# A change to a kernel

A Trainium2 kernel in raw Bass. Each change is traced through the code before it is run; then its result is given, and at the end why.

## The inputs

The reference program's inputs, by name, type and shape:

~~~text
x: float32 [2, 512, 128]
ctx_1024: float32 [2, 77, 128]
g_xattn: float32 [4]
g_ffn: float32 [4]
L0_xattn_Wq: float32 [128, 128]
L0_xattn_Wk: float32 [128, 128]
L0_xattn_Wv: float32 [128, 128]
L0_xattn_Wp: float32 [128, 128]
L0_xattn_focusing_factor: float32 []
L0_ffn_norm_weight: float32 [128]
L0_ffn_router_weight: float32 [16, 128]
L0_ffn_router_bias: float32 [16]
L0_ffn_fc1_weight: float32 [16, 512, 128]
L0_ffn_fc1_bias: float32 [16, 512]
L0_ffn_fc2_weight: float32 [16, 128, 512]
L0_ffn_fc2_bias: float32 [16, 128]
L1_xattn_Wq: float32 [128, 128]
L1_xattn_Wk: float32 [128, 128]
L1_xattn_Wv: float32 [128, 128]
L1_xattn_Wo: float32 [128, 128]
L1_xattn_pre_g: float32 [128]
L1_xattn_pre_b: float32 [128]
L1_xattn_ln_g: float32 [128]
L1_xattn_ln_b: float32 [128]
L1_ffn_Wq: float32 [128, 128]
L1_ffn_bq: float32 [128]
L1_ffn_Wk: float32 [128, 128]
L1_ffn_bk: float32 [128]
L1_ffn_Wv: float32 [128, 128]
L1_ffn_bv: float32 [128]
L1_ffn_Wo: float32 [128, 128]
L1_ffn_bo: float32 [128]
L1_ffn_Wg: float32 [128, 8]
L1_ffn_bg: float32 [8]
L1_ffn_W1: float32 [8, 128, 512]
L1_ffn_b1: float32 [8, 512]
L1_ffn_W2: float32 [8, 512, 128]
L1_ffn_b2: float32 [8, 128]
L1_ffn_g1: float32 [128]
L1_ffn_be1: float32 [128]
L1_ffn_g2: float32 [128]
L1_ffn_be2: float32 [128]
L2_xattn_W_q: float32 [128, 128]
L2_xattn_W_k: float32 [128, 128]
L2_xattn_W_v: float32 [128, 128]
L2_xattn_W_o: float32 [128, 128]
L2_xattn_b_o: float32 [128]
L2_ffn_router_w: float32 [128, 9]
L2_ffn_router_b: float32 [9]
L2_ffn_w1: float32 [8, 128, 512]
L2_ffn_w2: float32 [8, 512, 128]
L3_xattn_ln_gamma: float32 [128]
L3_xattn_ln_beta: float32 [128]
L3_xattn_w_q: float32 [128, 1024]
L3_xattn_w_kv: float32 [128, 2048]
L3_xattn_w_out: float32 [1024, 128]
L3_xattn_b_out: float32 [128]
L3_xattn_gate: float32 [1]
L3_ffn_w_router: float32 [128, 8]
L3_ffn_w1: float32 [8, 128, 512]
L3_ffn_b1: float32 [8, 512]
L3_ffn_w2: float32 [8, 512, 128]
L3_ffn_b2: float32 [8, 128]
~~~

## The kernel

This version passes the check below. Parts that the changes do not touch are left out, as marked.

~~~python
from contextlib import ExitStack
import numpy as np
import concourse.bass as bass
from concourse import mybir
F32 = mybir.dt.float32
BF16 = mybir.dt.bfloat16
U32 = mybir.dt.uint32
ALU = mybir.AluOpType
ACT = mybir.ActivationFunctionType
AX = mybir.AxisListType
P = 128
D = 128
B = 2
N = 512
T = B * N
NT = T // P
HT = NT // B
C = 77
F = 512
FC = F // P
SLOTS = 64
E0 = 16
E = 8
# ... lines 24 to 29 left out
UW = UB * P
# ... lines 31 to 34 left out
FULLS = 9
HALVES = 6
HALF = P // 2
BLOCKS = FULLS + HALVES // 2
ALL = B * BLOCKS
SETS = FULLS + HALVES
ALL_SETS = B * SETS
GROUPS = BLOCKS // 4
PAST_E = BLOCKS - E
LAST = 5
# ... lines 45 to 114 left out
def build(nc, wpack, rpack, cpack, ones_in, ctx_rows, x_in, up0, up, b_l0, b2_l1, b2_l3, scratch, rows, out):
    with ExitStack() as ctx:
# ... lines 117 to 119 left out
        def sem(name):
            if name not in sems:
                sems[name] = ctx.enter_context(nc.semaphore(name))
            return sems[name]
# ... lines 124 to 128 left out
        B2 = sb("B2", [E, 2, D])
# ... lines 130 to 147 left out
        GM = sb("GM", [P, NT, 16])
        GR = sb("GR", [P, NT, 16])
        GC = sb("GC", [P, NT, 16])
# ... lines 151 to 162 left out
        PS = ctx.enter_context(nc.psum_tensor("PS", [P, 8, 512], F32))
# ... lines 164 to 166 left out
        def r(name, rows=P):
            at, n = R_AT[name]
            return Rt[0:rows, at:at + n]
        def c(name, rows=P):
# ... lines 171 to 174 left out
        def big(rows, cols, dt=F32):
# ... lines 176 to 183 left out
        FALL = [big(P, FW) for _ in range(2)]
        FPARTS = ((C, 0, B * D), (P, B * D, B * D + N), (P, B * D + N, FW))
        FT = [[a[0:rows, lo:hi] for a in FALL] for rows, lo, hi in FPARTS]
        FR = [big(P, FW, BF16).rearrange("p (a f) -> p a f", f=D) for _ in range(4)]
# ... lines 188 to 192 left out
        LG, LW, ONESR = (big(P, T // 4) for _ in range(3))
        OVER, EVEN, OVERC, EVENC = (big(P, T // 4) for _ in range(4))
# ... lines 195 to 206 left out
        def cross_buffers(at, tiles_at, k, heads, chunks):
            units = heads // 8
            big_at[0] = at
            vt = [big(P, B * units * UW).rearrange("p (b u w) -> p b u w", b=B, u=units) for _ in range(2 if k == 3 else 1)]
            raw = [big(P, chunks * B * C).rearrange("p (c b k) -> p c b k", c=chunks, b=B) for _ in range(2)]
# ... lines 212 to 218 left out
            sc = [big(P, UW) for _ in range(4)]
            pt = [big(P, UW) for _ in range(3)]
            x = dict(vt=vt, raw=raw, kt=kt, vw=vw, sc=sc, pt=pt)
# ... lines 222 to 226 left out
        CROSS = {1: cross_buffers(16592, 0, 1, 8, 1), 2: cross_buffers(FC * N * 2, 0, 2, 16, 1),
# ... lines 228 to 233 left out
        PIE = [RINGW[:, j, 0:512].bitcast(BF16) for j in range(6)]
        PR = [a[:, n * N:(n + 1) * N] for a in (YT[:, :], flat_acc) for n in (0, 1)] + [big(P, N) for _ in range(4)]
# ... lines 236 to 245 left out
        XT = [big(P, FC * P) for _ in range(2)]
        HBLK = [big(P, FC * P).rearrange("p (c s) -> p c s", c=FC) for _ in range(2)]
        YS = [YT[:, n * D:(n + 1) * D] for n in range(4)] + [w(f"L0_W{n}T") for n in "qkvp"]
        XS1 = big_from(7000, P, BLOCKS * D).rearrange("p (n d) -> p n d", n=BLOCKS)
# ... lines 250 to 257 left out
        def rows_in(k, lo, hi):
            if k == 1:
                return XS1[:, lo:hi, :]
            return Y[:, lo:hi, :] if hi <= E else XS2[:, lo - E:hi - E, :]
        class Route:
            def __init__(self, b):
# ... lines 264 to 268 left out
                self.count, self.upto, self.ones = a[:, 28:44], a[:, 44:61], a[:, 62:78]
                self.limit, self.jump, self.over, self.most = a[:, 78:86], a[:, 86:94], a[:, 94:102], a[:, 102:103]
                self.filled = TMP[:, 0:4 * E].rearrange("p (e m) -> p e m", e=E)
                self.passed = TMP[:, 32:32 + 2 * E * SETS].rearrange("p (n e) -> p n e", n=SETS)
# ... lines 273 to 289 left out
        def bc(ap, n, axis):
            a = ap.unsqueeze(axis)
            shape = list(a.shape)
            shape[axis] = n
            return a.to_broadcast(shape)
        def half(b):
            return slice(HT * b, HT * b + HT)
        def cols(b):
            return slice(N * b, N * b + N)
        ROUTE = [Route(b) for b in range(B)]
        TRI, ONES16 = c("tri").bitcast(BF16), c("ones16").bitcast(BF16)
        ROUTE_AT = 15
        def group_of(g):
            return range(4 * (g % GROUPS), 4 * (g % GROUPS) + 4)
        def sets_of(i):
            return [i] if i < FULLS else [FULLS + 2 * (i - FULLS) + j for j in range(2)]
        def expert_sets(n):
            return [ALL_SETS * (n // ALL) + SETS * (n % ALL // BLOCKS) + j for j in sets_of(n % BLOCKS)]
        def block_of(u):
            i = u % SETS
            return BLOCKS * (u // SETS) + (i if i < FULLS else FULLS + (i - FULLS) // 2)
        def direct(k, b):
            return k > 1 or b == 1
        def routed(k):
            return E + 1 if k == 2 else E
        def route(k, b):
            return B * (k - 1) + b
        ROUTER = {1: "L1f_Wg", 2: "L2f_router", 3: "L3f_router"}
        GATED = {1: 0, 3: B}
        TURN_AT, LOGITS_AT, RANK_AT = {1: 1, 2: 0, 3: 0}, {1: 2, 2: 1, 3: 1}, {1: 4, 2: 4, 3: 4}
# ... lines 320 to 329 stand in the diff
        APPLY_STEP, BIAS_STEP = {2: 6, 3: 6}, 10
        def turn_at(k, g):
            return 0 if (k, g) == (1, 1) else TURNED_AT[g]
        def placed(k, b):
# ... lines 334 to 363 left out
            def do(self, ins):
                ins.then_inc(self.s, 1)
                self.n += 1
                self.eng.wait_ge(self.s, self.n)
# ... lines 368 to 382 left out
        def _(sp):
# ... lines 384 to 394 left out
            def load_experts(lo, hi):
                for n in range(lo, hi):
# ... lines 397 to 403 left out
            def spill(b, which):
                blocks = scratch[which].rearrange("(i j p) t -> i j p t", i=3, j=3)
                for n in range(3):
# ... lines 407 to 409 left out
                    src = PIE[3 * which + n][:, cols(b)].unsqueeze(1).to_broadcast([P, 3, N])
                    sp.dma_start(to[:, :, cols(b)].rearrange("r p t -> p r t"), src).then_inc(sem(f"spilled{b}_{which}"), 16)
            def stack(b, which, heads, signal):
                rows = scratch[which].rearrange("(r h) t -> r h t", h=16)
                for lo, hi in ((0, 64), (64, 72)):
                    sp.dma_start((QS, KS)[which][lo:hi, heads, cols(b)], rows[lo:hi, heads, cols(b)]).then_inc(sem(signal), 16)
# ... lines 416 to 436 left out
            def load_set(u):
# ... lines 438 to 440 left out
                chosen = ROUTE[b].expert_int[0:1, i:i + 1]
                src = up[sp.value_load(chosen, min_val=0, max_val=E - 1) + E * (k - 1)]
                if u >= RING:
                    sp.wait_ge(sem("block_out"), block_of(u - RING) + 1)
                else:
# ... lines 446 to 482 stand in the diff
                        ahead = u + 1
                if k < 3:
                    sp.wait_ge(sem("returned1"), 16 * HT * k)
                    sp.wait_ge(sem("returned1_late"), 16 * HT * k)
                    for u in range(ALL_SETS * k, ALL_SETS * k + RING):
                        load_set(u)
            for b in range(B):
                sp.wait_ge(sem("x_final"), b + 1)
                sp.dma_start(out[:, half(b), :], X[:, half(b), :]).then_inc(sem("stored"), 16)
            sp.wait_ge(sem("stored"), 16 * B)
        @block.gpsimd
        def _(pool):
# ... lines 495 to 500 left out
            def ln(b, double=False, shift=False):
                norms[0] += 1
                pool.wait_ge(sem("ln_var"), norms[0])
                f, var = RS[:, half(b), 0], MV[:, half(b), 1]
# ... lines 505 to 509 left out
                if shift:
                    st.do(ins)
                    ins = nc.gpsimd.tensor_tensor(SHIFT[:, half(b)], LESS[:, half(b)], f, ALU.mult)
# ... lines 513 to 527 left out
            def cross_clear(k):
                for vt in CROSS[k]["vt"]:
                    st.do(nc.gpsimd.memset(vt, 0.0))
            def cross_setup(k, heads, chunks, between=None):
                x = CROSS[k]
                for ch in range(chunks):
# ... lines 534 to 537 left out
                    for b in range(B):
                        if k < 3:
                            nc.gpsimd.tensor_tensor(x["kt"][:, b, hs, :], bc(x["raw"][0][:, ch, b, :], n, 1), bc(mask, C, 2), ALU.mult)
                        units = [(hs.start // 8, hs)] if n == 2 else [(u, slice(8 * u, 8 * u + 8)) for u in range(heads // 8)]
                        for u, part in units:
                            m = part.stop - part.start
                            at = (part.start - 8 * u) * C
                            dst = x["vt"][ch % len(x["vt"])][:, b, u, at:at + m * C].rearrange("p (h k) -> p h k", h=m)
                            ins = nc.gpsimd.tensor_tensor(dst, bc(x["raw"][1][:, ch, b, :], m, 1),
                                                          bc(mask[:, part.start - hs.start:part.stop - hs.start], C, 2), ALU.mult)
# ... lines 548 to 550 left out
            def cross_units(k, heads):
                x = CROSS[k]
                if k == 1:
                    ln(1, True)
                for u in range(NT * heads // 8):
# ... lines 556 to 559 left out
                    if k > 1 and u < OWN_NORMS:
                        continue
                    pool.wait_ge(sem("x_sum_ready"), UNITS0[k] + u + 1)
                    s = x["sc"][u % 4][:, 0:UK].rearrange("p (h k) -> p h k", h=8)
                    nc.gpsimd.tensor_tensor(s, s, bc(REC[:, u % 4, :], C, 2), ALU.mult).then_inc(sem("x_p_normed"), 1)
# ... lines 565 to 568 left out
            def pads(k):
                for n, s in enumerate(CROSS[k]["sc"]):
                    ins = nc.gpsimd.memset(s[:, UK:UW], 0.0)
                ins.then_inc(sem("pads_ready"), 1)
            def dispatch(k, b, t):
# ... lines 574 to 579 stand in the diff
                    dispatch(k, 0, t)
                    if t == 2:
                        ln(1)
# ... lines 583 to 590 stand in the diff
                for n in range(end - STORES, end):
                    pool.wait_ge(sem(f"block_stored{n % STORES}"), 16 * (n // STORES + 1))
            def bring(k, b):
                slots = ROUTE[b].slot_int
                if (k, b) == (3, 1):
                    pool.wait_ge(sem("near_known"), 1)
                    slots = ROUTE[b].near_int
# ... lines 598 to 602 left out
            cross_clear(1)
# ... lines 604 to 630 left out
                st.do(nc.gpsimd.tensor_tensor(MLEFT[:, :, :], m[:, :, :], MPB[:, :, 0, :], ALU.subtract))
                st.do(nc.gpsimd.tensor_copy(MPB[:, :, 1, :], MLEFT[:, :, :]))
                st.do(nc.gpsimd.tensor_tensor(MLEFT[:, :, :], MLEFT[:, :, :], MPB[:, :, 1, :], ALU.subtract))
                nc.gpsimd.tensor_copy(MPB[:, :, 2, :], MLEFT[:, :, :]).then_inc(sem("max_pieces"), 1)
            pool.wait_ge(sem("rows_filled"), 16 * B)
# ... lines 636 to 661 stand in the diff
        @block.scalar
        def _(act):
            st = Steps(act, sem("act_step"))
            inputs_ready(act)
            nc.scalar.activation(IDB[:, :], ident, ACT.Copy).then_inc(sem("idb_ready"), 1)
# ... lines 667 to 670 left out
            def transposed(b, dst, scale=None, bias=None, bank=None):
                turns[0] += 1
                act.wait_ge(sem("tp_done"), turns[0])
                src = PS[:, 6 + b if bank is None else bank, :]
                if scale is None:
                    ins = nc.scalar.activation(dst[:, cols(b)], src, ACT.Copy)
                else:
                    ins = nc.scalar.activation(dst[:, cols(b)], src, ACT.Identity, bias=bias, scale=scale)
                ins.then_inc(sem("tr_ready"), 1)
            def cross_raw(k, r, chunks, banks=(6, 7)):
                x = CROSS[k]
                lo, hi = 3 * r, min(3 * r + 3, chunks)
                act.wait_ge(sem("x_kv_done"), (k - 1) + r + 1)
                for i in range(2):
                    src = PS[:, banks[i], 0:(hi - lo) * B * C].rearrange("p (c b k) -> p c b k", c=hi - lo, b=B)
                    ins = nc.scalar.activation(x["raw"][i][:, lo:hi, :, :], src, ACT.Copy)
                ins.then_inc(sem("x_kv_raw"), 1)
            def cross_scored(k, r, scale):
                x = CROSS[k]
                act.wait_ge(sem("x_scored_done"), SCORED0[k] + r + 1)
                kt = x["kt"].rearrange("p b h k -> p (b h k)")
                for i in range(2):
                    if k == 2:
                        lo, hi = 462 * (2 * r + i), min(462 * (2 * r + i) + 462, B * 16 * C)
                        ins = nc.scalar.activation(kt[:, lo:hi], PS[:, 6 + i, 0:hi - lo], ACT.Copy, scale=scale)
                        continue
                    lo, n = 3 * r, min(3, 8 - 3 * r)
                    src = PS[:, 6 + i, 0:n * B * C].rearrange("p (h b k) -> p h b k", h=n, b=B)
                    turned_keys = x["kt"].rearrange("p b (h i) k -> p i h b k", i=2)
                    ins = nc.scalar.activation(turned_keys[:, i, lo:lo + n, :, :], src, ACT.Copy, scale=scale)
                ins.then_inc(sem("x_scored_ready"), 1)
            def cross_vw(k, n, units):
                x = CROSS[k]
# ... lines 704 to 708 left out
            def cross_tiles(k, heads, chunks, scale, turn_in):
                x = CROSS[k]
# ... lines 711 to 722 left out
                for s in range(units + 3):
# ... lines 724 to 735 left out
                    if s >= 3:
# ... lines 737 to 739 left out
                        for n, (lo, hi) in enumerate(((0, 3), (3, 5))):
                            act.wait_ge(sem("x_p_turned"), 2 * UNITS0[k] + 2 * u + n + 1)
                            nc.scalar.activation(x["pt"][u % 3][:, lo * P:hi * P], PS[:, 4 + n, 0:(hi - lo) * P], ACT.Copy)\
# ... lines 743 to 755 left out
            def half_exp(k, b):
                act.wait_ge(sem("router_shifted"), 1 + route(k, b) + 1)
                n = routed(k)
                nc.scalar.activation(GM[:, half(b), 0:n], GL[:, half(b), 0:n], ACT.Exp).then_inc(sem("router_exp"), 1)
# ... lines 760 to 840 left out
            def blocks(k, func):
                base = ALL * (k - 1)
                def rows_out(g):
                    act.wait_ge(sem("rows_turned"), B * GROUPS * (k - 1) + g + 1)
                    nc.scalar.activation(XT[g % 2], PS[:, 0, :], ACT.Copy).then_inc(sem("rows_turned_ready"), 1)
                def placed_out(b):
                    act.wait_ge(sem("half_placed"), placed(k, b) + 1)
                    to = XT[GROUPS * b % 2]
                    nc.scalar.activation(to[:, 0:2 * P], PS[:, 0, 0:2 * P], ACT.Copy).then_inc(sem("half_ready"), 1)
                    act.wait_ge(sem("rows_turned"), B * GROUPS * (k - 1) + GROUPS * b + 1)
# ... lines 851 to 855 left out
                for n in range(ALL):
# ... lines 857 to 878 left out
                    if k in GATED and n - 1 in COMB_AT[k]:
                        b = COMB_AT[k].index(n - 1)
                        act.wait_ge(sem("comb_turned"), GATED[k] + b + 1)
                        nc.scalar.activation(COMBT[0:E, cols(b)], PS[0:E, 5, :], ACT.Copy).then_inc(sem("combt_ready"), 1)
# ... lines 883 to 889 left out
            for b in range(B):
                transposed(b, YT)
                act.wait_ge(sem("l1_wo"), b + 1)
                nc.scalar.activation(ACC[:, half(b), :], tiles(b), ACT.Gelu).then_inc(sem("l1_wo_gelu"), 1)
            transposed(0, HTR)
            for b in range(B):
                clear = VS[:, half(b), :, :].rearrange("p t h d -> p t (h d)")
                nc.scalar.activation(clear, bc(c("cos"), HT, 1), ACT.Copy, scale=0.0).then_inc(sem("v_cleared"), 1)
# ... lines 898 to 912 left out
            for g in range(8):
                for i in range(16):
                    idx = 16 * g + i
                    act.wait_ge(sem("scores"), idx + 1)
# ... lines 917 to 939 left out
        def _(dve):
# ... lines 941 to 970 left out
            def count_larger(val, n, order, between=None):
                R, S, even, odd = FR
                blocks_of, heads = val.shape[1] // D, D // n
                vt = val.rearrange("p (a f) -> p a f", f=D)
# ... lines 975 to 1022 left out
            def focus_abs(fi, src, rows, groups):
                t1, t2 = (a.rearrange("p (g d) -> p g d", g=groups) for a in FT[fi])
                dve.wait_ge(sem("focus_less"), fi + 1)
                v.tensor_tensor(t2, src, t1, ALU.max).then_inc(sem("focus_abs"), 1)
# ... lines 1027 to 1040 left out
            def keep(fi, dst):
                rows, lo, hi = FPARTS[fi]
# ... lines 1043 to 1065 left out
            for b in range(B):
                keep(1 + b, QF[:, half(b), :]).then_inc(sem("qf_ready"), 1)
# ... lines 1068 to 1076 left out
            for b in range(B):
# ... lines 1078 to 1082 left out
                v.tensor_tensor(Y[:, half(b), :].rearrange("p t (i h) -> p t i h", i=8),
                                y[:, :, 0:D].rearrange("p t (i h) -> p t i h", i=8), bc(z, 8, 2), ALU.mult)\
# ... lines 1085 to 1094 left out
            def router(k, n, src):
                gl = GL[:, :, 0:n]
                st.do(v.tensor_copy(GL.rearrange("p (q h) e -> p q h e", h=2), src))
                st.do(v.tensor_reduce(G1[:, :], gl, AX.X, ALU.max))
                v.tensor_tensor(gl, gl, bc(G1[:, :], n, 2), ALU.subtract).then_inc(sem("router_shifted"), 1)
# ... lines 1100 to 1103 left out
                st.do(v.tensor_tensor(GR[:, :, 0:n], GM[:, :, 0:n], bc(G1[:, :], n, 2), ALU.mult))
# ... lines 1105 to 1108 left out
            src = LG
            for n in range(SLOTS // 8):
                top = TOP[:, 8 * n:8 * n + 8]
                st.do(v.max(top, src))
                if n < SLOTS // 8 - 1:
                    st.do(v.match_replace(LW, top, src, NEG))
                src = LW
# ... lines 1116 to 1149 left out
            for t in range(NT):
                slots = c("iota").bitcast(BF16).rearrange("p (s j) -> p s j", j=2)
                v.tensor_tensor(S0[:, t, :].rearrange("p (e s j) -> p e s j", e=E0, j=2), bc(slots, E0, 1),
                                bc(twice[:, t], SLOTS // 2, 2), ALU.is_equal).then_inc(sem("slots_ready"), 1)
# ... lines 1154 to 1159 left out
            st.do(v.tensor_tensor(GS[:, :, :], GS[:, :, :], bc(G2[:, :], E0, 2), ALU.mult))
# ... lines 1161 to 1182 left out
            def attended_bias(k, b):
                bias = r({2: "L2_bo", 3: "b_out"}[k])
                st.do(v.tensor_tensor(X[:, half(b), :], X[:, half(b), :], bc(bias, HT, 1), ALU.add))
            def cross_tiles(k, heads, tail, before):
                x = CROSS[k]
                per = heads // 8
                units = NT * per
                for s in range(units + 6):
# ... lines 1191 to 1197 left out
                    if s < units:
# ... lines 1199 to 1208 left out
                        v.tensor_tensor(a[:, 0], raw[:, 0], bc(ntop[:, 0], C, 2), ALU.add).then_inc(sem("x_s_shifted"), 1)
                        st.settle("x_s_shifted")
                    if 1 <= s <= units:
# ... lines 1212 to 1219 left out
                        if k > 1 and u < OWN_NORMS:
                            dve.wait_ge(sem("x_sum_ready"), UNITS0[k] + u + 1)
                            v.tensor_tensor(a, a, bc(REC[:, u % 4, :], C, 2), ALU.mult).then_inc(sem("x_p_normed"), 1)
# ... lines 1223 to 1232 left out
                        dve.wait_ge(sem("xh_ready"), {2: 12, 3: 16}[k])
                        attended_bias(k, 1)
                    if k > 1 and s == ROUTE_AT:
                        route_shift(k, 0)
# ... lines 1237 to 1243 stand in the diff
                            place_rows(0, t)
                    if k > 1 and s == units + 5:
                        ln_stats(1, X)
                        st.counted("xh_ready", B)
                        next_apply(1)
                        route_gates(k, 0)
            def route_bank(k, b):
                return 1 if (k, b) == (1, 0) else 5 if k > 1 and b else 6
            def route_shift(k, b):
                n = routed(k)
                gl, top = GL[:, half(b), 0:n], G1[:, half(b)]
                dve.wait_ge(sem("logits_done"), route(k, b) + 1)
                src = PS[:, route_bank(k, b), 0:HT * 16].rearrange("p (t e) -> p t e", t=HT)[:, :, 0:n]
                if k < 3:
                    st.do(v.tensor_tensor(gl, src, bc({1: r("bg"), 2: r("L2_router_b")}[k], HT, 1), ALU.add))
                    src = gl
                st.do(v.tensor_reduce(top, src, AX.X, ALU.max))
                v.tensor_tensor(gl, src, bc(top, n, 2), ALU.subtract).then_inc(sem("router_shifted"), 1)
                st.settle("router_shifted")
            def route_picks(k, b):
                ro, n = ROUTE[b], routed(k)
                gc, gm, gr = (a[:, half(b), 0:n] for a in (GC, GM, GR))
                order = c(f"order{n}")
                v.memset(ro.upto[:, 0:1], 0.0)
                st.do(v.memset(ro.ones, 1.0))
                dve.wait_ge(sem("router_exp"), 1 + route(k, b) + 1)
                left = gm
                for i in range(2):
                    hot = ro.hot[:, i, :, 0:n]
                    st.do(v.tensor_reduce(ro.gate[i], left, AX.X, ALU.max))
                    st.do(v.tensor_tensor(gc, left, bc(ro.gate[i], n, 2), ALU.is_equal))
                    st.do(v.scalar_tensor_tensor(out=gc, in0=bc(order, HT, 1), scalar=1.0, in1=gc, op0=ALU.add, op1=ALU.mult))
                    st.do(v.tensor_reduce(ro.key, gc, AX.X, ALU.max))
                    st.do(v.tensor_tensor(hot, gc, bc(ro.key, n, 2), ALU.is_equal))
                    if i == 0:
                        st.do(v.scalar_tensor_tensor(out=gr, in0=hot, scalar=-4.0, in1=gm, op0=ALU.mult, op1=ALU.add))
                        left = gr
                v.tensor_tensor(ro.both, ro.hot[:, 0, :, 0:E], ro.hot[:, 1, :, 0:E], ALU.add).then_inc(sem("picked"), 1)
                st.settle("picked")
                if k == 2:
                    st.do(v.tensor_copy(GC[:, half(b), E:E + 1], c("spare").unsqueeze(2)))
            def route_gates(k, b):
                ro, n = ROUTE[b], routed(k)
                gc, gm, scale = GC[:, half(b), 0:n], GM[:, half(b), 0:n], G2[:, half(b)]
                if k == 1:
                    st.do(v.tensor_tensor(scale, ro.gate[0], ro.gate[1], ALU.add))
                else:
                    st.do(v.tensor_reduce(scale, gm, AX.X, ALU.add))
                st.do(v.reciprocal(scale, scale))
                for i in range(2):
                    st.do(v.tensor_tensor(ro.gate[i], ro.gate[i], scale, ALU.mult))
                if k in GATED:
# ... lines 1296 to 1308 stand in the diff
                v.tensor_scalar(ro.limit, fulls, float(P), None, ALU.mult)
                st.do(v.scalar_tensor_tensor(out=ro.count[:, E:2 * E], in0=fulls, scalar=float(P), in1=total, op0=ALU.mult, op1=ALU.is_lt))
                st.do(v.tensor_tensor_scan(upto[:, 1:], ro.ones, ro.count, 0.0, ALU.mult, ALU.add))
# ... lines 1312 to 1319 stand in the diff
                own = TMP2[:, 2 * HT * (E + 1) * b:2 * HT * (E + 1) * b + 2 * HT * n].rearrange("p (i t e) -> p i t e", i=2, t=HT)
                st.do(v.tensor_tensor(own, ro.hot[:, :, :, 0:n], bc(table, 2, 1), ALU.mult))
# ... lines 1322 to 1327 stand in the diff
                st.do(v.tensor_tensor(ro.expert, ro.expert, ro.wrapped, ALU.add))
                v.tensor_scalar(ro.expert_int, ro.expert, float(E - 1), None, ALU.min).then_inc(sem("experts_known"), 1)
                st.settle("experts_known")
            def place_near(b):
                ro = ROUTE[b]
                away = ro.away.rearrange("p (i t e) -> p i t e", i=2, t=HT)
                near = c("near4").unsqueeze(1).unsqueeze(1).to_broadcast([P, 2, HT, 4])
                st.do(v.tensor_tensor(away, bc(ro.slot, 4, 3), near, ALU.subtract))
                st.do(v.scalar_tensor_tensor(out=ro.away, in0=ro.away, scalar=P + 0.5, in1=ro.away, op0=ALU.is_lt, op1=ALU.mult))
                st.do(v.tensor_tensor(ro.placed, away[:, 0], away[:, 1], ALU.max))
            def place_rows(b, t):
                v.tensor_tensor(PLACED[t], bc(c("count128"), HT, 1), bc(ROUTE[b].placed[:, t, :], P, 2), ALU.is_equal)\
                    .then_inc(sem("rows_placed"), 1)
            def combine_tiles(k, b, tiles_of):
                ro = ROUTE[b]
# ... lines 1343 to 1363 left out
            def split_last():
                ro = ROUTE[1]
# ... lines 1366 to 1370 left out
                limit = float(P * (BLOCKS - LAST))
                st.do(v.tensor_scalar(ro.near, ro.slot, limit, None, ALU.is_lt))
# ... lines 1373 to 1388 left out
            def add_bias(k, b):
                dve.wait_ge(sem("moe_bias"), GATED[k] + b + 1)
                if k == 1:
                    ins = v.tensor_tensor(ACC[:, half(b), :], tiles(5), XH[:, half(b), :], ALU.add)
                else:
                    ins = v.tensor_copy(ACC[:, half(b), :], tiles(5))
                ins.then_inc(sem("bias_added"), 1)
                st.settle("bias_added")
            def blocks(k, after):
                base = ALL * (k - 1)
                for i in range(ALL):
# ... lines 1400 to 1402 left out
                        dve.wait_ge(sem(f"block_stored{n % STORES}"), 16 * (n // STORES))
                    v.tensor_copy(YS[n % STORES], PS[:, 3 + n % 2, 0:D]).then_inc(sem("block_copied"), 1)
                    if i == LOGITS_AT[k]:
                        route_shift(k, 1)
# ... lines 1407 to 1417 stand in the diff
                        split_last()
                    if k == 3 and SHARES_AT <= i < SHARES_AT + 2 * LAST:
                        last_shares(i - SHARES_AT)
                    if i in RETURN_AT[k]:
                        after[RETURN_AT[k].index(i)](0)
# ... lines 1423 to 1426 left out
            def level1_residual(b):
                dve.wait_ge(sem("l1_wo_gelu"), b + 1)
                st.do(v.tensor_tensor(Y[:, half(b), :], ACC[:, half(b), :], XH[:, half(b), :], ALU.add))
                add_to_x(b, Y[:, half(b), :], 1)
# ... lines 1431 to 1443 left out
            for b in range(B):
                dve.wait_ge(sem("qk_done"), 2 * b + 1)
                for which in range(2):
# ... lines 1447 to 1453 left out
                    if b:
# ... lines 1455 to 1457 left out
                        continue
# ... lines 1459 to 1465 left out
            for b in range(B):
                dve.wait_ge(sem("v_done"), b + 1)
                v.tensor_tensor(VS[:, half(b), :, 0:8], PS[:, 4 + b, :].rearrange("p (t h i) -> p t h i", t=HT, i=8),
                                bc(r("bv"), HT, 1).rearrange("p t (h i) -> p t h i", i=8), ALU.add).then_inc(sem("v_ready"), 1)
# ... lines 1470 to 1478 left out
            def heads_out(g):
# ... lines 1480 to 1484 left out
                v.tensor_tensor(Y[:, half(b), 32 * g4:32 * g4 + 32].rearrange("p t (j i) -> p t j i", i=8),
                                o[:, :, :, 0:8], bc(rec, 8, 3), ALU.mult).then_inc(sem("heads_ready"), 1)
                st.settle("heads_ready")
            def attention_residual(b):
                dve.wait_ge(sem("l1f_o"), b + 1)
                v.tensor_tensor(TMP[:, :].rearrange("p (t d) -> p t d", t=HT), tiles((7, 5)[b]), bc(r("bo"), HT, 1), ALU.add)\
                    .then_inc(sem("l1f_read"), 1)
                st.settle("l1f_read")
                st.do(v.tensor_tensor(Y[:, half(b), :], TMP[:, :].rearrange("p (t d) -> p t d", t=HT), XH[:, half(b), :], ALU.add))
# ... lines 1494 to 1496 left out
            def scale_out():
                for name in ("g2", "be2"):
                    st.do(v.tensor_scalar(r(name), r(name), TG[:, 5:6], None, ALU.mult))
                for b in range(B):
                    st.do(v.tensor_tensor(X[:, half(b), :], X[:, half(b), :], bc(r("be2"), HT, 1), ALU.add))
# ... lines 1502 to 1508 left out
            for g in range(8):
                for p in range(8):
# ... lines 1511 to 1513 left out
                        attention_residual(0)
                    if (g, p) == (6, 3):
                        route_shift(1, 0)
                        route_picks(1, 0)
# ... lines 1518 to 1524 stand in the diff
            attention_residual(1)
            def out_stats(b):
                combine(1, b)
                ln_stats(b, ACC)
# ... lines 1529 to 1549 left out
            def level2_out(b):
                combine(2, b)
                add_to_x(b, ACC[:, half(b), :], 6)
# ... lines 1553 to 1560 left out
            def finish(b):
                combine(3, b)
                ins = v.scalar_tensor_tensor(out=X[:, half(b), :], in0=ACC[:, half(b), :], scalar=TG[:, 7:8],
                                             in1=X[:, half(b), :], op0=ALU.mult, op1=ALU.add)
                if b:
                    st.do(ins)
                    dve.wait_ge(sem("last_added"), LAST)
                    ins = v.scalar_tensor_tensor(out=X[:, half(b), :], in0=tiles(7), scalar=TG[:, 7:8],
                                                 in1=X[:, half(b), :], op0=ALU.mult, op1=ALU.add)
# ... lines 1570 to 1575 left out
        def _(pe):
# ... lines 1577 to 1579 left out
            def turn(m, b, src, ready, value, bank=None):
                turns[m, b] = len(turns) + 1
                pe.wait_ge(sem(ready), value)
                for j in range(HT):
                    ins = tp(PS[:, 6 + b if bank is None else bank, j * P:(j + 1) * P], src[:, HT * b + j, :], ident)
# ... lines 1585 to 1589 left out
            def keep_busy(bank, n):
                for _ in range(n):
                    mm(PS[:, bank, 0:N // 2], ident, c("cos")[:, 0:N // 2], start=True, stop=True)
            def cross_kv(k, r, chunks, wk, wv, keys, banks=(6, 7)):
                lo, hi = 3 * r, min(3 * r + 3, chunks)
                if r:
                    pe.wait_ge(sem("x_kv_raw"), (k - 1) + r)
                for ch in range(lo, hi):
                    at = (ch - lo) * B * C
# ... lines 1599 to 1601 left out
            def cross_scored(k, r, wq):
                x = CROSS[k]
# ... lines 1604 to 1610 left out
                for i in range(2):
                    if k == 2:
                        lo, hi = 462 * (2 * r + i), min(462 * (2 * r + i) + 462, B * 16 * C)
                        ins = mm(PS[:, 6 + i, 0:hi - lo], wq, kt[:, lo:hi], start=True, stop=True)
                        continue
# ... lines 1616 to 1621 left out
            def cross_vw(k, n, units, wo):
                x = CROSS[k]
# ... lines 1624 to 1631 left out
                for i in range(UB):
                    out_i = PS[:, 6, i * D:(i + 1) * D] if i < 3 else PS[:, 7, (i - 3) * D:(i - 2) * D]
                    if k < 3:
                        ins = mm(out_i, x["vt"][0][:, b, u, i * P:(i + 1) * P], wo, start=True, stop=True)
                        continue
                    pairs = sorted({min(i * P // (2 * C), 3), min((i * P + P - 1) // (2 * C), 3)})
                    for pair in pairs:
                        ch = 4 * u + pair
                        ins = mm(out_i, x["vt"][ch % 2][:, b, u, i * P:(i + 1) * P], wo[:, ch * D:(ch + 1) * D],
                                 start=(pair == pairs[0]), stop=(pair == pairs[-1]))
                ins.then_inc(sem("x_vw_done"), 1)
            def cross_tiles(k, heads, chunks, wq, tm, norms):
                x = CROSS[k]
# ... lines 1645 to 1657 left out
                for s in range(units + 5):
                    if s < units:
# ... lines 1660 to 1663 left out
                        elif b and j == 0 and hh == 0:
                            turned(tm, 1)
                        if k > 1 and s == 1:
                            pe.wait_ge(sem("block_copied"), ALL * (k - 1))
# ... lines 1668 to 1710 left out
            def route_bank(k, b):
                return 1 if (k, b) == (1, 0) else 5 if k > 1 and b else 6
            def half_logits(k, b, m):
                turned(m, b)
                n = routed(k)
                for t in range(HT):
                    ins = mm(PS[:, route_bank(k, b), t * 16:t * 16 + n], tile_of(HTR, b, t), w(ROUTER[k]), start=True, stop=True)
# ... lines 1718 to 1726 left out
            def blocks(k, m, norms, next_m=None, next_norm=None):
                base = ALL * (k - 1)
                def rows_turn(g):
                    b, at = g // GROUPS, group_of(g)
                    pe.wait_ge(sem(f"rows_loaded{b}_{at.start // 4}"), 16 * k)
                    if g:
                        pe.wait_ge(sem("rows_turned_ready"), B * GROUPS * (k - 1) + g)
                    for n, i in enumerate(at):
                        ins = tp(PS[:, 0, n * P:(n + 1) * P], rows_in(k, i, i + 1)[:, 0, :], ident)
                    ins.then_inc(sem("rows_turned"), 1)
                def direct_rows(b):
                    if b:
                        pe.wait_ge(sem("rows_turned_ready"), B * GROUPS * (k - 1) + GROUPS * b)
                    for half in range(2):
# ... lines 1741 to 1744 left out
                        ins.then_inc(sem(("half_placed", "rows_turned")[half]), 1)
                def first(n):
# ... lines 1747 to 1752 left out
                    else:
                        pe.wait_ge(sem("rows_turned_ready"), B * GROUPS * (k - 1) + g + 1)
# ... lines 1755 to 1763 left out
                def second(n):
# ... lines 1765 to 1767 left out
                    if base + n >= 2:
                        pe.wait_ge(sem("block_copied"), base + n - 1)
# ... lines 1770 to 1774 left out
                def add_last(n):
                    j = n - (ALL - LAST)
                    pe.wait_ge(sem("last_placed"), j + 1)
                    pe.wait_ge(sem("block_copied"), base + n + 1)
# ... lines 1779 to 1787 left out
                for n in range(ALL):
# ... lines 1789 to 1805 left out
                    if k in GATED and n in COMB_AT[k]:
# ... lines 1807 to 1810 left out
                        else:
                            pe.wait_ge(sem("slots_known"), route(k, 1) + 1)
                            pe.wait_ge(sem("rows_turned_ready"), B * GROUPS * (k - 1) + GROUPS + 1)
# ... lines 1814 to 2014 left out
            def attend(g, p):
# ... lines 2016 to 2022 left out
                for i in (2 * p, 2 * p + 1):
# ... lines 2024 to 2028 left out
                    mm(PS[:, 4 + idx % 2, :], KS[0:75, h, k0:k0 + P], QS[0:75, h, cols(b)], start=True, stop=True)\
                        .then_inc(sem("scores"), 1)
# ... lines 2031 to 2098 left out
def kernel(**inputs):
# ... lines 2100 to 2103 left out
    order = np.array([8 * (i % 16) + i // 16 for i in range(D)])
# ... lines 2105 to 2125 left out
    rows = {
        "g_xattn": a["g_xattn"], "g_ffn": a["g_ffn"], "gate": a["L3_xattn_gate"], "focus": a["L0_xattn_focusing_factor"].reshape(1),
        "ln_g": a["L1_xattn_ln_g"], "ln_b": a["L1_xattn_ln_b"],
        "bv": a["L1_ffn_bv"], "bo": a["L1_ffn_bo"], "g1": a["L1_ffn_g1"], "be1": a["L1_ffn_be1"],
        "g2": a["L1_ffn_g2"], "be2": a["L1_ffn_be2"], "bg": a["L1_ffn_bg"], "L2_bo": a["L2_xattn_b_o"],
        "L2_router_b": a["L2_ffn_router_b"], "b_out": a["L3_xattn_b_out"],
# ... lines 2132 to 2156 left out
    rows = [nc.dram_tensor(f"rows{b}", (ROWS, D), F32).ap() for b in range(B)]
# ... lines 2158 to 2161 left out
~~~

## The check

Each version is built for the chip and then run in the instruction-level simulator with its race detector on. The run must end, and the outputs must be finite and agree with the reference within bounds. A version can fail by a data race, a semaphore race, a deadlock, NaN or inf, wrong values, a read of memory that it has not written, or a refusal by the build. The simulator fills memory that was never written with NaN and refuses most reads of bytes that still belong to an earlier tile.

## Change 1, to the kernel above

~~~diff
--- before.py
+++ after.py
@@ -320,10 +320,9 @@
         COMB_AT = {1: (11, 14), 3: (12, 15)}
         PREPARE_AT, SCORED_AT = {1: (), 2: (4, 6, 8)}, {1: (7, 8, 10), 2: (10, 11, 12)}
         VW_AT, NEXT_AT = {1: (11, 12, 13, 15), 2: (14, 16, 17, 18)}, {1: 22, 2: 22}
-        RETURN_AT, ROWS_AT = {1: (18, 19, 20, 21), 2: (19, 20, 21), 3: (20,)}, {1: 11, 2: 12, 3: 12}
+        RETURN_AT = {1: (18, 19, 20, 21), 2: (19, 20, 21), 3: (20,)}
         TURNED_AT = {1: 2, 2: 4, 3: 9, 4: 14, 5: 16}
-        SENT_AT = (1, 2, 4, 5)
-        SPLIT_AT, SHARES_AT = 8, 13
+        SPLIT_AT, SHARES_AT = 9, 13
         OWN_NORMS = 4
         SCORED0 = {2: 0, 3: 3}
         NORM_OF = {(2, 1): 16, (2, 0): 17, (3, 1): 20, (3, 0): 21}
@@ -446,37 +445,29 @@
                     sp.wait_ge(sem("expert_used"), E0)
                 r = E0 + u
                 sp.dma_start(RINGW[:, r % RING, :], src).then_inc(sem(f"expert_loaded{r % RING}"), 16)
-            def load_rows(k, b):
-                sp.wait_ge(sem(f"dispatched{b}"), 16 * 2 * HT * k)
-                if k == 1:
-                    sp.wait_ge(sem("scores"), P)
-                if b:
-                    sp.wait_ge(sem("rows_turned"), B * GROUPS * (k - 1) + GROUPS)
-                for n, (lo, hi) in enumerate(((0, 4), (4, 8), (8, BLOCKS))):
-                    if direct(k, b) and n == 0:
-                        continue
-                    src = rows[b][lo * P:hi * P, :].rearrange("(n p) d -> p n d", p=P)
-                    sp.dma_start(rows_in(k, lo, hi), src).then_inc(sem(f"rows_loaded{b}_{n}"), 16)
             for u in range(RING):
                 load_set(u)
             for k in (1, 2, 3):
                 ahead = ALL_SETS * (k - 1) + RING
-                load_rows(k, 0)
                 for i in range(ALL):
                     n = ALL * (k - 1) + i
-                    if i == ROWS_AT[k]:
-                        load_rows(k, 1)
                     if k == 3 and i == SPLIT_AT + 1:
                         sp.wait_ge(sem("slots_sent"), 1)
                         sp.dma_start(rows[1][BLOCKS * P:BLOCKS * P + 16, :].rearrange("r (p n) -> (r p) n", n=16), ROUTE[1].sent)\
                             .then_inc(sem("slots_stored"), 16)
-                    if k == 3 and i == SPLIT_AT + 3:
+                    if k == 3 and i == SPLIT_AT + 2:
                         sp.wait_ge(sem("slots_stored"), 16)
                         every = rows[1][BLOCKS * P:BLOCKS * P + 16, :].rearrange("(o r) p -> o (r p)", o=1)
                         sp.dma_start(SGR, every.to_broadcast([P, 4 * N])).then_inc(sem("slots_spread"), 16)
                     if n < 3 * ALL - LAST:
                         sp.wait_ge(sem("block_copied"), n + 1)
                         b, m = i // BLOCKS, i % BLOCKS
+                        if m == 0:
+                            sp.wait_ge(sem(f"dispatched{b}"), 16 * 2 * HT * k)
+                            if not direct(k, b):
+                                sp.wait_ge(sem(f"rows_loaded{b}_0"), 16)
+                        elif m % 4 == 0:
+                            sp.wait_ge(sem(f"rows_loaded{b}_{m // 4}"), 16 * k)
                         sp.dma_start(rows[b][m * P:(m + 1) * P, :], YS[n % STORES]).then_inc(sem(f"block_stored{n % STORES}"), 16)
                     for u in range(ahead, min(expert_sets(n)[-1] + RING + 1, ALL_SETS * k)):
                         load_set(u)
@@ -574,6 +565,17 @@
                 for i in range(2):
                     at = bass.IndirectOffsetOnAxis(ap=ROUTE[b].slot_int[:, i, t:t + 1], axis=0)
                     nc.gpsimd.indirect_dma_start(rows[b], at, XH[:, HT * b + t, :], None).then_inc(sem(f"dispatched{b}"), 16)
+            def load_rows(k, b):
+                pool.wait_ge(sem(f"dispatched{b}"), 16 * 2 * HT * k)
+                if k == 1:
+                    pool.wait_ge(sem("scores"), P)
+                if b:
+                    pool.wait_ge(sem("rows_turned"), B * GROUPS * (k - 1) + GROUPS)
+                for n, (lo, hi) in enumerate(((0, 4), (4, 8), (8, BLOCKS))):
+                    if direct(k, b) and n == 0:
+                        continue
+                    src = rows[b][lo * P:hi * P, :].rearrange("(n p) d -> p n d", p=P)
+                    nc.gpsimd.dma_start(rows_in(k, lo, hi), src).then_inc(sem(f"rows_loaded{b}_{n}"), 16)
             def dispatch_first(k):
                 pool.wait_ge(sem("slots_known"), route(k, 0) + 1)
                 for t in range(HT):
@@ -583,8 +585,6 @@
             def dispatch_second(k):
                 pool.wait_ge(sem("slots_known"), route(k, 1) + 1)
                 for t in range(HT):
-                    if k > 1:
-                        pool.wait_ge(sem("block_copied"), ALL * (k - 1) + RANK_AT[k] + SENT_AT[t])
                     dispatch(k, 1, t)
             def stored(k, b):
                 end = ALL * (k - 1) + BLOCKS * (b + 1) - (LAST if (k, b) == (3, 1) else 0)
@@ -636,26 +636,34 @@
             pool.wait_ge(sem("slots_known"), 1)
             for t in range(HT):
                 dispatch(1, 0, t)
-            pool.wait_ge(sem("scores"), P)
+            load_rows(1, 0)
             cross_clear(2)
             cross_setup(2, 16, 1, lambda: ln(1))
             dispatch_second(1)
             pads(2)
+            load_rows(1, 1)
             stored(1, 0)
             bring(1, 0)
             for n in range(2):
                 ln(0)
             cross_units(2, 16)
             dispatch_first(2)
-            cross_clear(3)
+            for vt in CROSS[3]["vt"][0:1]:
+                st.do(nc.gpsimd.memset(vt, 0.0))
+            load_rows(2, 0)
+            for vt in CROSS[3]["vt"][1:2]:
+                st.do(nc.gpsimd.memset(vt, 0.0))
             dispatch_second(2)
+            load_rows(2, 1)
             cross_setup(3, 16, 8)
             stored(2, 0)
             bring(2, 0)
             ln(0, True)
             cross_units(3, 16)
             dispatch_first(3)
+            load_rows(3, 0)
             dispatch_second(3)
+            load_rows(3, 1)
             for b in range(B):
                 stored(3, b)
                 bring(3, b)
@@ -1237,7 +1245,9 @@
                     if k > 1 and s == ROUTE_AT + 1:
                         route_picks(k, 0)
                     if k > 1 and s == ROUTE_AT + 3:
+                        route_spans(k, 0)
                         route_slots(k, 0)
+                        route_experts(0)
                     if k > 1 and s == ROUTE_AT + 4:
                         place_near(0)
                         for t in range(HT):
@@ -1296,13 +1306,10 @@
                     st.do(v.tensor_tensor(gc, gm, ro.both, ALU.mult))
                     v.tensor_tensor(gc, gc, bc(scale, n, 2), ALU.mult).then_inc(sem("gates_dense"), 1)
                     st.settle("gates_dense")
-            def route_slots(k, b):
-                ro, n = ROUTE[b], routed(k)
-                table = GC[:, half(b), 0:n]
-                gm = table[:, :, 0:E]
+            def route_spans(k, b):
+                ro = ROUTE[b]
                 dve.wait_ge(sem("ranked"), route(k, b) + 1)
-                ranks = PS[:, route_bank(k, b), 64:64 + 5 * E].rearrange("p (t e) -> p t e", e=E)
-                total, rank = ranks[:, HT, :], ranks[:, 0:HT, :]
+                total = PS[:, route_bank(k, b), 64 + HT * E:64 + (HT + 1) * E]
                 fulls, upto = ro.count[:, 0:E], ro.upto
                 st.do(v.tensor_tensor(ro.filled, bc(total, 4, 2), bc(c("fills"), E, 1), ALU.is_gt))
                 st.do(v.tensor_reduce(fulls, ro.filled, AX.X, ALU.add))
@@ -1312,8 +1319,13 @@
                 st.do(v.tensor_scalar(ro.most, upto[:, E:E + 1], float(FULLS), None, ALU.max))
                 st.do(v.tensor_scalar(ro.over, upto[:, E + 1:], ro.most, 0.0, ALU.subtract, ALU.max))
                 st.do(v.scalar_tensor_tensor(out=upto[:, E + 1:], in0=ro.over, scalar=-0.5, in1=upto[:, E + 1:], op0=ALU.mult, op1=ALU.add))
-                v.tensor_tensor(gm, rank, bc(ro.limit, HT, 1), ALU.is_ge)
                 st.do(v.tensor_tensor(ro.jump, upto[:, E:2 * E], upto[:, 1:E + 1], ALU.subtract))
+            def route_slots(k, b):
+                ro, n = ROUTE[b], routed(k)
+                upto, table = ro.upto, GC[:, half(b), 0:n]
+                gm = table[:, :, 0:E]
+                rank = PS[:, route_bank(k, b), 64:64 + HT * E].rearrange("p (t e) -> p t e", e=E)
+                st.do(v.tensor_tensor(gm, rank, bc(ro.limit, HT, 1), ALU.is_ge))
                 st.do(v.scalar_tensor_tensor(out=gm, in0=gm, scalar=float(P), in1=bc(ro.jump, HT, 1), op0=ALU.mult, op1=ALU.mult))
                 st.do(v.tensor_tensor(gm, gm, rank, ALU.add))
                 st.do(v.scalar_tensor_tensor(out=gm, in0=bc(upto[:, 0:E], HT, 1), scalar=float(P), in1=gm, op0=ALU.mult, op1=ALU.add))
@@ -1322,6 +1334,9 @@
                 st.do(v.tensor_reduce(ro.slot, own, AX.X, ALU.add))
                 v.tensor_copy(ro.slot_int, ro.slot).then_inc(sem("slots_known"), 1)
                 st.settle("slots_known")
+            def route_experts(b):
+                ro = ROUTE[b]
+                upto = ro.upto
                 st.do(v.tensor_tensor(ro.passed, bc(upto[:, 1:], SETS, 1), bc(c("starts"), 2 * E, 2), ALU.is_le))
                 st.do(v.tensor_reduce(ro.expert, ro.passed, AX.X, ALU.add))
                 st.do(v.tensor_scalar(ro.wrapped, ro.expert, E - 0.5, -float(E), ALU.is_gt, ALU.mult))
@@ -1407,11 +1422,20 @@
                     if i == LOGITS_AT[k] + 1:
                         route_picks(k, 1)
                     if i == RANK_AT[k]:
+                        route_spans(k, 1)
+                    if i == RANK_AT[k] + 1:
                         route_slots(k, 1)
+                    if i == RANK_AT[k] + 2:
                         place_near(1)
+                        route_experts(1)
+                    if i == RANK_AT[k] + 3:
+                        place_rows(1, 0)
+                        place_rows(1, 1)
+                    if i == RANK_AT[k] + 4:
+                        place_rows(1, 2)
+                        place_rows(1, 3)
+                    if i == RANK_AT[k] + 5:
                         route_gates(k, 1)
-                    if RANK_AT[k] < i <= RANK_AT[k] + HT:
-                        place_rows(1, i - RANK_AT[k] - 1)
                     if k in GATED and i - 3 in COMB_AT[k]:
                         add_bias(k, COMB_AT[k].index(i - 3))
                     if k == 3 and i == SPLIT_AT:
@@ -1518,7 +1542,9 @@
                     if g and p == (7 if g == 6 else 5):
                         heads_out(g - 1)
                     if (g, p) == (6, 7):
+                        route_spans(1, 0)
                         route_slots(1, 0)
+                        route_experts(0)
                         route_gates(1, 0)
                         scale_out()
             heads_out(7)
~~~

### Trace

1. The diff in order.
 - Constants: `ROWS_AT` and `SENT_AT` go; `SPLIT_AT` goes 8 to 9.
 - SP: `load_rows` goes. The slots spread keeps trip 11 (8+3, now 9+2). Stores gain waits at m = 0, 4, 8 on `dispatched{b}` and `rows_loaded{b}_{n}`.
 - Pool: gains `load_rows`; `dispatch_second` loses its `block_copied` wait; `cross_clear(3)` is split around `load_rows(2, 0)`; a bare `scores` wait is replaced.
 - Vector: `route_slots` becomes `route_spans`, `route_slots`, `route_experts`. For half 1 they run at block trips 4, 5, 6 (RANK_AT=4), with `place_near` at 6, `place_rows` at 7 and 8, `route_gates` at 9. Half 0 runs the three parts together.

2. Constants: BLOCKS = 9+3 = 12, ALL = 24, GROUPS = 3, HT = 4. A half's dispatch gives 4*2*16 = 128 per level, which is `16 * 2 * HT * k`. `rows_loaded{b}_1` and `_2` get 16 per level. `rows_loaded0_0` gets 16 only for (1,0), the sole non-direct case, and the new wait asks 16 there. Every value is reachable, and each semaphore has one load in flight.

3. Do stores to `rows[b]` overtake the Pool's reads? m=0..3 overwrite rows 0 to 511: for (1,0) after `rows_loaded0_0`, otherwise after all dispatches, since no load reads them. m=4 waits for the load of 4..7 and m=8 for 8..11. The Trainium skill says the full semaphore count means the data has landed. This closes for DRAM.

4. Is the load itself ordered after dispatch? `pool.wait_ge(sem(f"dispatched{b}"), 16 * 2 * HT * k)` precedes it. Shared issue order is not needed.

5. Are the load destinations free? For b=1, `rows_turned` must reach 6(k-1)+3: 3, 9, 15. That means groups 1 and 2, and in level 1 group 0 too, have been read by TensorE transposes. The loads rewrite the same `rows_in` ranges. For (1,0), the `scores` wait to P remains inside `load_rows`; it also precedes `cross_clear(2)`, so the removed bare wait is replaced. For (2,0) and (3,0), SP formerly stood behind all `block_copied` and `returned1` of the earlier level. The Pool stands behind `slots_known`, which Vector sets at unit trip 18, after `attended_bias(k, 1)` and the preceding level's combines in its queue. That carries the needed ordering.

6. Does `dispatch_second` without `block_copied` write `rows[1]` too early? It still waits for `slots_known` at route(k,1)+1, so slot_int is written. XH half 1 fed the logits. The level before was returned and combined before X could produce them. The removed values, 4+1, 4+2, 4+4, 4+5 past the base, look like pacing; no printed buffer depends on them.

7. Can the Pool block a producer? In level 1, `load_rows(1, 1)` needs three groups turned. Those need `load_rows(1, 0)`, issued earlier. `cross_setup(2)` is also earlier. In level 2, `load_rows(2, 1)` waits for 9, reached at about block 4 by TURNED_AT {1:2, 2:4}; groups 1 and 2 need `load_rows(2, 0)`, already issued. `cross_setup(3)` follows. In level 3, `load_rows(3, 1)` precedes both `bring` calls. No cycle appears in printed lines.

8. SP at i=12 waits for `dispatched1`. The Pool sends after Vector trip 5, far ahead. SP loading experts for half 1 waits for Vector trip 6. Vector trip 6 needs a store eight blocks older if the YS list of eight sets STORES, so SP is not needed there. This closes.

9. Do values survive the split? `ro.limit`, `ro.jump` and `ro.upto` occupy columns 78:86, 86:94 and 44:61. Vector waits on each `st.do`. `ro.filled` and `ro.passed` occupy TMP 0:32 and 32:272, and `own` sits in TMP2. `route_experts(1)` needs only `upto` and its own outputs. It now runs after `place_near(1)` and before `place_rows`; the placement of `ro.placed` and `ro.away` is left out, so overlap with `passed` cannot be judged. `gm` now has `st.do`, where the old write was covered by the next one.

10. Rank PSUM: `rank = PS[:, route_bank(k, b), 64:64 + HT * E]` is now read at trip 5 instead of 4. Could TensorE reuse the bank? For (1,1) the bank is 6. `SCORED_AT[1]` starts at 7, and `cross_scored(2)` writes `PS[:, 6 + i, ...]`. `second(7)` waits for `block_copied` at base+6. Copy 5 raises it to 6 before `route_slots(1, 1)` runs, so that wait alone does not cover the read; formerly it did. Other waits at the head of `cross_scored` (lines 1604-1610) and the position in the loop are left out. A printed guard for the neighbouring case, `pe.wait_ge(sem("slots_known"), route(k, 1) + 1)`, shows that TensorE can wait for this signal explicitly before reusing a routing bank. The question stays open: the skill says same bank and quadrant collide.

11. For (2,1) and (3,1) the bank is 5. The group-3 turn at block 9 needs placed rows, issued on trips 7 and 8 after trip 5; the combine turn at 12 waits for `slots_known`. This closes on those lines.

12. Trip 8 still ends `place_rows(1, 3)`, the same trip as before (4+4), so the turn at 9 sees no later signal. PLACED is rewritten from trip 7, long after half 0 was turned. `route_gates` at 9 precedes `split_last` at 9 in the loop body, and half 1's gates are turned at 14 or 15. Its overwrite of GC comes after `own` consumed the table.

13. SP at trip 10 waits for `slots_sent` from Vector trip 9, then at 11 for the stored copy; shares begin at 13. These agree. The CROSS[3] clears both still follow `dispatch_first(2)` and precede `cross_setup(3)`.

14. The moved loads and stores all have closing waits. The riskiest access is the late rank read from bank 6, which a data race could reach if TensorE's unseen waits omit `slots_known`. No printed line proves that omission. For the moved loads, the closing line is `sp.wait_ge(sem(f"rows_loaded{b}_{m // 4}"), 16 * k)`. The forecast is a pass, with the data race on bank 6 as the main alternative.

Verdict before the run: it passes the check (chance of passing: 64 in 100).

### Result

The version passed the check. It also gave the right result on a Trainium2 chip.

## Why change 1 passed

A near version failed with a data race:

~~~text
RaceCondition: Single-core race (core 0)
WRITE(rows1) without proper synchronization with prior op WRITE(rows1) that updates dispatched1 to 16, but this WRITE only waited on dispatched1 >= 0. Both are SDMA packets (numbered per (queue, engine) ring, over the whole run, in the order their producers registered them): prior is packet #11 on SWDGE queue 0 (qPoolDynamic) engine 0; current is packets on HWDGE queue of SP (qSPDynamicHW) engines 0,1,2,3,4,5,6,7,8,9,10,11,12,13,14,15 (#96 on engine 0): different DMA queues, and nothing but a waited semaphore orders packets across queues. Remedy: wait the earlier DMA's semaphore before issuing [cut]
[cut]
~~~

From that version to this one:

~~~diff
--- before.py
+++ after.py
@@ -463,4 +463,10 @@
                         sp.wait_ge(sem("block_copied"), n + 1)
                         b, m = i // BLOCKS, i % BLOCKS
+                        if m == 0:
+                            sp.wait_ge(sem(f"dispatched{b}"), 16 * 2 * HT * k)
+                            if not direct(k, b):
+                                sp.wait_ge(sem(f"rows_loaded{b}_0"), 16)
+                        elif m % 4 == 0:
+                            sp.wait_ge(sem(f"rows_loaded{b}_{m // 4}"), 16 * k)
                         sp.dma_start(rows[b][m * P:(m + 1) * P, :], YS[n % STORES]).then_inc(sem(f"block_stored{n % STORES}"), 16)
                     for u in range(ahead, min(expert_sets(n)[-1] + RING + 1, ALL_SETS * k)):
~~~

The weakest place is the store of a half's first block into `rows[b]`. A direct half (`k > 1 or b == 1`) builds blocks 0 to 3 from placed rows in PSUM, so `load_rows` skips n = 0. Copying block 0 therefore proves nothing about the scatter into `rows[b]`.

In the passing kernel SP ran `load_rows(1, 1)` at trip 11, so its own queue had waited for `dispatched1` to reach 128 before the store of trip 12. The change moves that wait to the Pool.

The near version had no replacement. Its message names an SP write to rows1 against a Pool write that raises `dispatched1` to 16, with only `dispatched1 >= 0` waited. The pair is likely the first level 1 dispatch and the store of block 12. The differing lines supply the wait: `sp.wait_ge(sem(f"dispatched{b}"), 16 * 2 * HT * k)`, which is 128k, the full count of 4 × 2 dispatches per level. SP's later stores follow that wait in order. The other added waits keep stores behind `load_rows` reads; the near version lacked them too, but its printed message reports no race over them.

The deciding rule is in the message and the Trainium skill's DMA page: only a waited semaphore orders packets on different queues. The version also gave the right result on the chip.

The trace in hindsight. Step 3 decided it: first-block stores go "after all dispatches", which is the near version's missing order. Step 14 names `rows_loaded{b}_{m // 4}` as the closing line, yet the reported pair needs the `dispatched{b}` wait.

Step 11 is wrong in one point: for (2,1) there is no combine turn, since `GATED` holds only levels 1 and 3. The condition of its `slots_known` branch is also left out.

Step 10's arithmetic holds (copy 5 makes `block_copied` 6, the value `second(7)` needs). Its bank 6 doubt rested on left-out lines; the simulator reported no race there. Steps 5 and 9 also lean partly on left-out lines.

To carry over. When a DMA load and its semaphore wait move to another queue, check which later DMAs on the old queue were ordered only by that wait, especially where a skipped load leaves no data dependence to replace it.
